# A change to a kernel

A Trainium2 kernel in raw Bass. Each change is traced through the code before it is run; then its result is given, and at the end why.

## The inputs

From the reference program:

~~~python
kernel_name = 'mk_gnn_preln_d2_gnn_r8_e4c010'
~~~

The reference program's inputs, by name, type and shape:

~~~text
x: float32 [2500, 256]
src: int32 [40000]
dst: int32 [40000]
edge_attr_128: float32 [40000, 128]
edge_attr_64: float32 [40000, 64]
L0_gnn_W1: float32 [256, 256]
L0_gnn_att_src1: float32 [4, 64]
L0_gnn_att_dst1: float32 [4, 64]
L0_gnn_b1: float32 [256]
L0_gnn_W2: float32 [256, 256]
L0_gnn_att_src2: float32 [1, 256]
L0_gnn_att_dst2: float32 [1, 256]
L0_gnn_b2: float32 [256]
L1_gnn_W_node: float32 [256, 128]
L1_gnn_b_node: float32 [128]
L1_gnn_W_edge: float32 [128, 128]
L1_gnn_b_edge: float32 [128]
L1_gnn_W_dist: float32 [64, 128]
L1_gnn_b_dist: float32 [128]
L1_gnn_W_comb: float32 [256, 256]
~~~

## The kernel

This version passes the check below. Parts that the changes do not touch are left out, as marked.

~~~python
from contextlib import ExitStack
import concourse.bass as bass
from concourse import mybir
FP32 = mybir.dt.float32
BF16 = mybir.dt.bfloat16
I32 = mybir.dt.int32
ALU = mybir.AluOpType
ACT = mybir.ActivationFunctionType
AX_X = mybir.AxisListType.X
P = 128
N, E = 2500, 40000
D = 256
HID = 128
DE, DC = 128, 64
NT = (N + P - 1) // P
NPAD = NT * P
NLAST = N - (NT - 1) * P
TE = 125
ET = E // TE
KR = 4
ER = ET // KR
EC = KR * TE
STEPS = ET + NT
VC = 4
VP = STEPS // VC
RING = 20
SUM_LAG = 3
LIST = 10
LOAD = 12
# ... lines 30 to 35 stand in the diff
DIV_MUL = -(-(1 << DIV_SHIFT) // NB)
NEG = -1.0e38
SKIP = 1 << 20
SLOPE = 0.2
EPS = 1e-5
def bcast(ap, dims):
    return bass.AP(tensor=ap.tensor, offset=ap.offset, ap=[ap.ap[0], *dims])
def backwards(ap):
    step, n = ap.ap[-1]
    return bass.AP(tensor=ap.tensor, offset=ap.offset + step * (n - 1), ap=[*ap.ap[:-1], [-step, n]])
def chain(eng, sem):
    count = [0]
    def link(ins):
        count[0] += 1
        ins.then_inc(sem, 1)
        eng.wait_ge(sem, count[0])
    return link
class Kernel:
    def __init__(self, nc, ctx):
        self.nc, self.ctx = nc, ctx
        self.sems = []
    def sb(self, name, shape, dt=FP32, ctx=None):
        return (ctx or self.ctx).enter_context(self.nc.sbuf_tensor(name, shape, dt))
    def ps(self, name, shape, dt=FP32, ctx=None):
        return (ctx or self.ctx).enter_context(self.nc.psum_tensor(name, shape, dt))
    def sem(self, name):
        self.sems.append(self.nc.alloc_semaphore(name=name))
        return self.sems[-1]
# ... lines 64 to 67 left out
    def dram(self, name, shape, dt=FP32):
        return self.nc.dram_tensor(name, shape, dt).ap()
def keep_for_all(k):
    k.x = k.sb("x_nodes", [P, NT, D])
    k.nodes = k.sb("nodes", [P, NT, D + 4])
    k.ident = k.sb("ident", [P, P])
# ... lines 74 to 79 stand in the diff
    k.stop_rev = k.sb("stop_rev", [ER, EC])
    k.stop = k.sb("stop", [ER, EC])
    k.row_stop_rev = k.sb("row_stop_rev", [4, ER])
    k.row_stop = k.sb("row_stop", [4, ER])
    k.row_first = k.sb("row_first", [ER, 1], I32)
    k.step_tile_p = k.sb("step_tile_p", [VP, VC], I32)
    k.edge_tile = k.sb("edge_tile", [1, STEPS // LIST, LOAD], I32)
    k.node_tile_before = k.sb("node_tile_before", [1, STEPS // LIST + 1, LOAD], I32)
    k.step_src = k.sb("step_src", [TE, STEPS], I32)
    k.step_dst = k.sb("step_dst", [TE, STEPS])
    k.start_at = k.sb("start_at", [P, NT], I32)
    k.start_rev = k.sb("start_rev", [P, NT], I32)
    k.w1 = k.sb("w1_ext", [P, 2, D + 8])
    k.w2 = k.sb("w2_ext", [P, 2, D + 2])
    k.wn = k.sb("w_node", [P, 2, HID])
    k.b1 = k.sb("b1_cols", [P, 2])
    k.b2 = k.sb("b2_row", [P, D])
    k.bn = k.sb("bn_row", [P, HID])
    k.w_edge_comb = k.sb("w_edge_comb", [DE, D])
    k.w_comb1 = k.sb("w_comb1", [HID, D])
# ... lines 100 to 117 stand in the diff
    step_i = sb("step_i", [VP, VC], I32)
    step_f = sb("step_f", [VP, VC])
    room = k.mask_b[0:ER, :, :].rearrange("p t b -> p (t b)").bitcast(I32)
    dst_i, src_i, prev_i, next_i, src_b, src_bf = (room[:, i * EC:(i + 1) * EC] for i in range(6))
    src_bf = src_bf.bitcast(FP32)
    dst_f = sb("dst_f", [ER, EC])
    src_f = sb("src_f", [ER, EC])
    next_f = sb("next_f", [ER, EC])
    src_a = sb("src_a", [ER, EC], BF16)
    src_bt = sb("src_bt", [TE, ET])
# ... lines 128 to 130 left out
    passed = sb("passed", [ER, KR, STEPS], BF16)
    ones_b = sb("ones_b", [P, 1], BF16)
    below = k.nodes[0:ER, :, :].rearrange("p i c -> p (i c)").bitcast(BF16)[:, 0:KR * NPAD].rearrange(
# ... lines 134 to 140 left out
    rows = iota_f[:, 0:NT * TE].rearrange("p (i q) -> p i q", q=TE)
    cmp = k.nodes[:, :, :].rearrange("p i c -> p (i c)")[:, 0:NT * TE].rearrange("p (i q) -> p i q", q=TE)
# ... lines 143 to 145 left out
    tab_f = sb("tab_f", [1, 2, STEPS + SUM_LAG])
# ... lines 147 to 149 left out
    ps_t = k.ps("prep_t", [TE, KR, P], FP32, tmp)
    ps_r = k.ps("prep_r", [ER, 512], FP32, tmp)
    ps_s = k.ps("prep_s", [P, 512], FP32, tmp)
# ... lines 153 to 161 left out
    a_out = k.sem("a_out")
    a_in = [k.sem(f"a_in{i}") for i in range(4)]
# ... lines 164 to 184 left out
    def _(pool):
        link = chain(pool, pool_chain)
        pool.iota(part_i[:, :], [[0, 1]], base=0, channel_multiplier=1).then_inc(consts, 1)
# ... lines 188 to 204 left out
        for c in range(VC):
            at = bass.IndirectOffsetOnAxis(ap=k.step_tile_p[:, c:c + 1], axis=0)
            pool.indirect_dma_start(src_v[:, c, :], None, k.src_rows, at, bounds_check=ET - 1,
                                    oob_is_err=False).then_inc(step_rows, 16)
            pool.indirect_dma_start(dst_v[:, c, :], None, k.dst_rows, at, bounds_check=ET - 1,
                                    oob_is_err=False).then_inc(step_rows, 16)
        pool.wait_ge(tile_idx, 1)
        for i in range(NT):
            pool.indirect_dma_start(rows[:, i, :], None, k.dst_rows,
                                    bass.IndirectOffsetOnAxis(ap=node_row[:, i:i + 1], axis=0),
                                    bounds_check=ET - 1, oob_is_err=False).then_inc(rows_in, 16)
    @block.sync
    def _(sp):
# ... lines 218 to 220 left out
        sp.dma_start(prev_i[0:1, 1:EC], dst[0:EC - 1].rearrange("(a n) -> a n", a=1)).then_inc(edges_in, 16)
        sp.dma_start(prev_i[1:ER, :], dst[EC - 1:E - 1].rearrange("(p j) -> p j", j=EC)).then_inc(edges_in, 16)
        sp.dma_start(next_i[0:ER - 1, :], dst[1:E - EC + 1].rearrange("(p j) -> p j", j=EC)).then_inc(edges_in, 16)
        sp.dma_start(next_i[ER - 1:ER, 0:EC - 1],
                     dst[E - EC + 1:E].rearrange("(a n) -> a n", a=1)).then_inc(edges_in, 16)
        sp.wait_ge(rows_ready, 2)
# ... lines 227 to 240 stand in the diff
            cols = EC * width
            for c in range(0, cols, 500):
                sp.dma_start(flat[:, c:c + 500], zeros[:, 0:500]).then_inc(zero_out, 16)
    @block.tensor
    def _(pe):
        pe.wait_ge(consts, 8)
        pe.wait_ge(passed_ready, 1)
        for c in range(KR):
            pe.matmul(ps_r[0:1, 0:STEPS], ones_b[0:ER, :], passed[:, c, :], start=c == 0, stop=c == KR - 1)
# ... lines 250 to 289 left out
    def _(dve):
        link = chain(dve, dve_chain)
# ... lines 292 to 302 left out
        dve.tensor_copy(src_a[:, :], src_b[:, :]).then_inc(a_ready, 1)
# ... lines 304 to 310 left out
        for c in range(KR):
            last = dve.tensor_scalar(passed[:, c, :], iota_f[0:ER, 0:STEPS], key_f[:, c:c + 1], None, ALU.is_gt)
# ... lines 313 to 318 left out
        link(dve.tensor_tensor(k.keep[:, :], prev_i[:, :], dst_i[:, :], ALU.is_equal))
        link(dve.tensor_tensor(next_f[:, :], next_i[:, :], dst_i[:, :], ALU.is_equal))
        dve.tensor_scalar(k.stop[:, :], k.keep[:, :], -1.0, -NEG, ALU.add, ALU.mult)
        link(dve.tensor_reduce(rowflag[:, 0:1], next_f[:, :], AX_X, ALU.min))
        link(dve.tensor_reduce(rowflag[:, 1:2], k.keep[:, :], AX_X, ALU.min))
# ... lines 324 to 330 stand in the diff
        link(dve.tensor_copy(k.step_tile_p[:, :], ps_s[0:VP, 0:VC]))
        dve.sem_inc(step_idx, 1)
        link(dve.tensor_tensor(win[:, :], step_f[:, :], ps_s[0:VP, 0:VC], ALU.subtract))
        link(dve.tensor_scalar(win[:, :], win[:, :], float(NT - 1), float(P), ALU.min, ALU.mult))
        link(dve.memset(tab_f[:, :, :], 0.0))
        link(dve.tensor_scalar(tab_f[:, 0, 0:STEPS], ps_r[0:1, 0:STEPS], float(ET - 1), None, ALU.min))
        link(dve.tensor_tensor(tab_f[:, 1, SUM_LAG:STEPS + SUM_LAG], iota_f[0:1, 0:STEPS], tab_f[:, 0, 0:STEPS], ALU.subtract))
        link(dve.tensor_scalar(tab_f[:, 1, :], tab_f[:, 1, :], float(NT - 1), None, ALU.min))
        dve.tensor_copy(k.edge_tile[:, :, 0:LIST], tab_f[:, 0, 0:STEPS].rearrange("a (i s) -> a i s", s=LIST))
        dve.tensor_copy(k.node_tile_before[:, STEPS // LIST, 0:SUM_LAG], tab_f[:, 1, STEPS:STEPS + SUM_LAG])
        dve.tensor_copy(k.node_tile_before[:, 0:STEPS // LIST, 0:LIST], tab_f[:, 1, 0:STEPS].rearrange("a (i s) -> a i s", s=LIST))
        dve.wait_ge(tiles_ready, 1)
        link(dve.tensor_scalar(node_tile_f[:, :], ps_n[:, 0:NT], float(ET - 1), None, ALU.min))
# ... lines 344 to 353 left out
        dve.tensor_scalar(k.stop_rev[:, :], ps_r[:, 0:EC], -1.0, -NEG, ALU.add, ALU.mult)
        dve.tensor_copy(k.row_stop_rev[:, :], ps_s[0:4, 128:128 + ER])
        dve.tensor_copy(k.row_stop[:, :], ps_s[0:4, 256:256 + ER]).then_inc(tr_used, 1)
    def rest_vector(dve):
        link = links[0]
# ... lines 359 to 363 left out
        for c in range(VC):
            last = dve.tensor_copy(k.step_src[:, c * VP:(c + 1) * VP], ps_t[:, c, 0:VP])
# ... lines 366 to 372 left out
        link(dve.tensor_tensor(cmp[:, :, :], rows[:, :, :], node_b, ALU.is_lt))
        link(dve.tensor_reduce(count[:, :], cmp[:, :, :], AX_X, ALU.add))
        link(dve.tensor_tensor(cmp[:, :, :], rows[:, :, :], node_b, ALU.is_equal))
# ... lines 376 to 380 left out
        link(dve.tensor_scalar(count[:, :], node_tile[:, :], float(2 * EC), float(EC - 1), ALU.mult, ALU.add))
# ... lines 382 to 384 left out
        for i in range(4):
            dve.wait_ge(a_in[i], 16)
    def masks(dve, v):
        share = bass.ds(v * (ET // NT), ET // NT)
# ... lines 389 to 395 stand in the diff
        @block.gpsimd
        def _(pool):
            pool.wait_ge(start_ready, 1)
            pool.wait_ge(zero_out, 16 * 10)
    k.tile_idx = tile_idx
    return rest, masks
def at_least(eng, sem, value):
    if not isinstance(value, int) or value > 0:
        eng.wait_ge(sem, value)
def rolled(eng, n, body):
    body(0)
    with eng.Fori(1, n - 1) as it:
        body(it)
    body(n - 1)
def rolled_with(eng, n, upto, body):
    body(0, True)
    with eng.Fori(1, min(upto, n - 1)) as it:
        body(it, True)
    for it in range(upto, n - 1):
        body(it, False)
    body(n - 1, upto >= n)
def step_list(eng, regs, table, i, n):
    eng.load(regs, table[0:1, bass.ds(i, 1), 0:len(regs)].rearrange("a i s -> a (i s)"))
    return [eng.snap(r, min_val=0, max_val=n - 1) for r in regs]
def load_weights(k, block, tmp, bank, x, w1, att_s1, att_d1, b1, w2, att_s2, att_d2, b2, w_node, b_node, w_edge, b_edge,
                 w_dist, b_dist, w_comb):
    nc = k.nc
    H, C = att_s1.shape
    att = k.sb("att", [P, 4, D], FP32, tmp)
    prod = k.sb("att_prod", [P, 2, D], FP32, tmp)
    we = k.sb("w_edge", [DE, HID], FP32, tmp)
    wet = k.sb("w_edge_t", [HID, DE], FP32, tmp)
    wc2 = k.sb("w_comb2", [HID, D], FP32, tmp)
    be = k.sb("b_edge", [HID, 1], FP32, tmp)
    rest = k.sb("bias_rest", [DC + 1, D], FP32, tmp)
    part = k.sb("bias_part", [DC + 1, D], BF16, tmp)
# ... lines 432 to 441 left out
        return bass.AP(tensor=ap.tensor, offset=ap.offset, ap=[[0, P], [1, n]])
    @block.scalar
    def _(act):
# ... lines 445 to 453 left out
        act.dma_start(k.w1[:, :, 0:D], w1.rearrange("(c p) n -> p c n", p=P)).then_inc(loaded, 16)
        act.dma_start(k.w2[:, :, 0:D], w2.rearrange("(c p) n -> p c n", p=P)).then_inc(loaded, 16)
# ... lines 456 to 463 left out
    def fold_tensor(pe):
        pe.wait_ge(loaded, 16 * 19)
        pe.wait_ge(k.tile_idx, 1)
        pe.transpose(pt[:, 0:DE], we[:, :], k.ident[:, :]).then_inc(turned, 1)
# ... lines 468 to 473 left out
        link = chain(dve, dve_chain)
# ... lines 475 to 478 left out
    def fold_vector(dve):
        link = links[0]
# ... lines 481 to 487 left out
        dve.tensor_copy(wet[:, :], pt[:, 0:DE]).then_inc(turned_out, 1)
# ... lines 489 to 501 left out
def project_nodes(k, name, block, tmp, x_in, sums_in, w, heads, table, table_dram, alpha, bias=None,
                  spread_out=None, between=None, alongside=None):
# ... lines 504 to 530 left out
    width = table.shape[2]
    links = []
    @block.vector
    def _(dve):
        link = chain(dve, dve_chain)
# ... lines 536 to 538 left out
        if norm:
            def stat(it):
                for s in range(2):
# ... lines 542 to 547 left out
                    dve.bn_stats(stats[:, tile, :].rearrange("p a c -> p (a c)"),
                                 x_in[:, tile, :].rearrange("p a c -> p (a c)")).then_inc(stat_chain, 1)
            def add_sums(v):
                tile = bass.ds(v, 1)
                to = x_in[:, tile, :].rearrange("p a c -> p (a c)")
# ... lines 553 to 571 left out
    def _(pool):
        for i in range(NT if heads else 0):
            pool.wait_ge(out_ready, i + 1)
            pool.indirect_dma_start(k.spread[heads], bass.IndirectOffsetOnAxis(ap=k.start_at[:, i:i + 1], axis=0),
                                    alpha[:, i, :], None, bounds_check=E - 1,
                                    oob_is_err=False).then_inc(spread_out, 16)
    @block.sync
    def _(sp):
        view = table_dram.rearrange("(i p) c -> p i c", p=P)
        for i in range(0, NT, CH):
            sp.wait_ge(out_ready, i + CH)
            sp.dma_start(view[:, i:i + CH, :], table[:, i:i + CH, :]).then_inc(stored, 16)
        if heads:
            sp.dma_start(k.alpha_dram[heads].rearrange("(i p) c -> p i c", p=P),
                         alpha[:, :, :]).then_inc(stored, 16)
# ... lines 587 to 617 left out
    def _(pe):
# ... lines 619 to 631 left out
        def body(it):
            for s in range(2):
                v = 2 * it + s
                if not isinstance(v, int) or v + 1 < NT:
# ... lines 636 to 639 left out
    def _(dve):
        link = links[0]
        def keep(v, s):
            dve.wait_ge(projected, v + 1)
            tile = bass.ds(v, 1)
            to = table[:, tile, :].rearrange("p a c -> p (a c)")
            if heads:
                dve.tensor_copy(to.rearrange("p (h c) -> p h c", h=heads)[:, :, D // heads], ones[:, :])
                dve.tensor_copy(to.rearrange("p (h c) -> p h c", h=heads)[:, :, 0:D // heads],
                                ps_o[s][:, 0:D].rearrange("p (h c) -> p h c", h=heads))
                dve.tensor_copy(alpha[:, tile, :].rearrange("p a c -> p (a c)"),
                                ps_o[s][:, D:D + 2 * heads]).then_inc(out_ready, 1)
            else:
                dve.tensor_tensor(to, ps_o[s][:, :], bias[:, :], ALU.add).then_inc(out_ready, 1)
        def scale(v, s):
            at_least(dve, h_turned, v - 1)
            tile = bass.ds(v, 1)
            sums = x_in[:, tile, :].rearrange("p a (h c) -> p (a h) c", h=sums_in)[:, :, 0:D // sums_in]
            dve.tensor_tensor(h[:, s, :].rearrange("p (h c) -> p h c", h=sums_in), sums,
                              bcast(inv[:, tile, :], [[1, sums_in], [0, D // sums_in]]), ALU.mult
                              ).then_inc(h_ready, 1)
        if not norm:
            link(dve.reciprocal(inv[:, :, :], x_in.rearrange("p i (h c) -> p i h c", h=sums_in)[:, :, :, D // sums_in]))
            scale(0, 0)
            scale(1, 1)
        def body(it):
            for s in range(2):
                v = 2 * it + s
                if not norm and (not isinstance(v, int) or v + 2 < NT):
                    scale(v + 2, s)
                if alongside:
# ... lines 671 to 677 stand in the diff
    groups = ET // G
    PICKS = 4
    alpha_dram = k.alpha_dram[H]
    spread = k.spread[H]
    max_rev = k.dram(name + "max_rev", [E, H])
    ex_rows = k.dram(name + "ex_rows", [ET, H * TE])
    outer = ExitStack()
    with outer:
        as_t = k.sb(name + "as_t", [TE, ET, H], FP32, outer)
        turns = k.sb(name + "turns", [P, 2, H * EC], FP32, outer)
        sparse = turns[0:ER, :, :].rearrange("p a n -> p (a n)").rearrange("p (j c) -> p j c", c=W)
        first = k.sb(name + "first", [ER, W], FP32, outer)
# ... lines 690 to 692 left out
        with inner:
            parts = k.sb(name + "parts", [NA, 3, H, NB], BF16, inner)
            room = k.x[:, 0:NT - 1, :].rearrange("p i c -> p (i c)")
            used = PICKS * G * H * NB
            picked = room[0:TE, 0:used].rearrange("p (s g h b) -> p s g h b", s=PICKS, g=G, h=H)
            tab = room[0:NA, used:used + NB * W].rearrange("p (b w) -> p b w", w=W)
            rest = room[0:NA, used + NB * W:used + NB * W + H * NB].rearrange("p (h b) -> p h b", h=H)
            staged = k.sb(name + "staged", [NA, PICKS, G * TE + P - TE], BF16, inner)
            ps = [k.ps(f"{name}pick{i}", [P, G, H, NB], FP32, inner) for i in range(PICKS)]
# ... lines 702 to 705 left out
            staged_ready = k.sem(name + "staged_ready")
            staged_odd = k.sem(name + "staged_odd")
# ... lines 708 to 711 left out
            def _(sp):
                sp.dma_start(tab[:, :, :], alpha_dram[0:N, :].rearrange("(a b) h -> a b h", b=NB)).then_inc(tab_in, 16)
                sp.wait_ge(spread_out, 16 * NT)
                sp.dma_start(sparse, spread.rearrange("(p j) c -> p j c", j=EC)).then_inc(sparse_in, 16)
            @block.vector
            def _(dve):
# ... lines 718 to 724 left out
                def body(it):
                    for s in range(PICKS):
                        g = PICKS * it + s
                        dve.wait_ge(rows_read, g + 1)
                        at_least(dve, summed, g + 1 - PICKS)
                        mask = bcast(k.mask_b[:, bass.ds(g * G, G), :], [[NB, G], [0, H], [1, NB]])
                        dve.tensor_tensor(picked[:, s, :, :, :], ps[s][0:TE, :, :, :], mask, ALU.mult).then_inc(masked, 1)
                        if not isinstance(g, int) or g > 0:
                            add_up(g - 1, (s - 1) % PICKS)
                        if H == 1 and s % 2 == 1 and (not isinstance(g, int) or g + PICKS < groups):
                            stage(g + PICKS, s)
                def stage(g, s):
                    dve.tensor_copy(staged[:, s, 0:G * TE], k.onehot_a[:, bass.ds(g * (G * TE), G * TE)]
                                    ).then_inc(staged_odd, 1)
# ... lines 739 to 741 left out
                def add_up(g, s):
                    dve.wait_ge(masked, g + 1)
                    dve.tensor_reduce(as_t[:, bass.ds(g * G, G), :], picked[:, s, :, :, :], AX_X,
# ... lines 745 to 748 left out
            def _(act):
                def body(it):
                    for s in range(0, PICKS, 2 if H == 1 else 1):
                        g = PICKS * it + s
                        at_least(act, rows_read, g + 1 - PICKS)
                        act.activation(staged[:, s, 0:G * TE], k.onehot_a[:, bass.ds(g * (G * TE), G * TE)],
                                       ACT.Copy).then_inc(staged_ready, 1)
                rolled(act, groups // PICKS, body)
            @block.gpsimd
            def _(pool):
                pool.memset(staged[:, :, G * TE:], 0.0).then_inc(ends_preset, 1)
# ... lines 760 to 769 stand in the diff
                pe.wait_ge(ends_preset, 1)
                def body(it):
                    for s in range(PICKS):
                        g = PICKS * it + s
                        if H > 1:
                            pe.wait_ge(staged_ready, g + 1)
                        else:
                            pe.wait_ge((staged_ready, staged_odd)[s % 2], PICKS // 2 * it + s // 2 + 1)
                        at_least(pe, masked, g + 1 - PICKS)
                        for j in range(G):
                            for n in range(3):
                                last = pe.matmul(ps[s][:, j, :, :], staged[:, s, j * TE:j * TE + P],
# ... lines 782 to 784 left out
        tmp = outer
# ... lines 786 to 788 left out
        full = k.x[0:ER, 0:NT - 1, :].rearrange("p i c -> p (i c)")[:, 0:W * EC].rearrange("p (w j) -> p w j", w=W)
# ... lines 790 to 798 left out
        rev = [k.ps(f"{name}rev{i}", [P, 512], FP32, tmp) for i in range(H)]
        fwd = [k.ps(f"{name}fwd{i}", [P, 512], FP32, tmp) for i in range(H)]
        small_r, small_f = fwd[H - 1], rev[0]
        def sem(n):
            return k.sem(name + n)
# ... lines 804 to 814 left out
        def _(sp):
            sp.wait_ge(max_ready, 1)
            sp.dma_start(max_rev.rearrange("(p j) h -> p j h", j=EC), max_rows[:, :, :]).then_inc(max_out, 16)
            sp.wait_ge(ex_ready, 1)
            to = ex_rows.rearrange("(p c) (h q) -> p h c q", c=KR, h=H)
            for h in range(H):
# ... lines 821 to 826 stand in the diff
                pool.indirect_dma_start(node_max[:, i, :], None, max_rev,
                                        bass.IndirectOffsetOnAxis(ap=k.start_rev[:, i:i + 1], axis=0),
                                        bounds_check=E - 1, oob_is_err=False).then_inc(max_in, 16)
            pool.wait_ge(ex_preset, 1)
            pool.wait_ge(ex_out, 16 * H)
            for c in range(VC):
                pool.indirect_dma_start(ex_v[:, c, :, :].rearrange("p h q -> p (h q)"), None, ex_rows,
                                        bass.IndirectOffsetOnAxis(ap=k.step_tile_p[:, c:c + 1], axis=0),
                                        bounds_check=ET - 1, oob_is_err=False).then_inc(ex_in, 16)
# ... lines 836 to 879 left out
        def _(dve):
# ... lines 881 to 894 left out
            dve.tensor_copy(local[:, 0, :], max_rows[:, EC - 1, :]).then_inc(local_ready, 1)
# ... lines 896 to 914 left out
            link(dve.tensor_tensor_scan(F[:, H - 1, :], k.stop[:, :], fwd[H - 1][0:ER, 0:EC], NEG, ALU.add, ALU.max))
            dve.tensor_copy(local[:, 1, :], F[:, :, EC - 1]).then_inc(local_f_ready, 1)
# ... lines 917 to 922 left out
            for h in range(H):
                last = dve.tensor_tensor_scan(F[:, h, :], k.stop[:, :], fwd[h][0:ER, 0:EC], carry[:, 1, h:h + 1],
# ... lines 925 to 931 left out
            for h in range(H):
                dve.tensor_tensor(score[:, h, :], fwd[h][0:ER, 0:EC], own_d[:, h, :], ALU.add).then_inc(fwd_used, 1)
# ... lines 934 to 940 left out
            link(dve.tensor_tensor(node_max[:, :, :], node_max[:, :, :], alpha[:, :, 0:H], ALU.max))
            dve.tensor_tensor(self_e[:, :, :], alpha[:, :, 0:H], alpha[:, :, H:W], ALU.add)
            link(dve.tensor_tensor(node_max[:, :, :], node_max[:, :, :], alpha[:, :, H:W], ALU.add))
# ... lines 944 to 947 left out
            for h in range(H):
                loop = table[:, :, h * (D // H + 1):(h + 1) * (D // H + 1)]
                dve.tensor_tensor(loop, loop, bcast(self_x[:, :, h], [[H, NT], [0, D // H + 1]]), ALU.mult)
            for h in range(H):
# ... lines 952 to 958 stand in the diff
    LAST = STEPS - 1
    AHEAD = 8
    iters = tiles // PER_ITER
    tmp = ExitStack()
    with tmp:
        def sb(n, shape, dt=FP32):
            return k.sb(name + n, shape, dt, tmp)
        def sem(n):
            return k.sem(name + n)
        idx = sb("idx", [TE, RING], I32)
# ... lines 969 to 975 stand in the diff
        attrs_t = sb("attrs_t", [DE, 2, 2, P])
        parts = sb("parts", [P, 2, GROUP, D + HID])
        ps_t = [k.ps(f"{name}turn{i}", [DE, 2, P], FP32, tmp) for i in range(2)]
        ps_p = [k.ps(f"{name}part{i}", [P, D + HID], FP32, tmp) for i in range(2)]
        idx_ready = sem("idx_ready")
        msg_ready = sem("msg_ready")
# ... lines 982 to 986 left out
        x_in = sem("x_in")
        attrs_in = [sem(f"attrs_in{g}") for g in range(2)]
        turned = sem("turned")
        turned_out = sem("turned_out")
        parts_made = sem("parts_made")
# ... lines 992 to 997 stand in the diff
                at_least(sp, turned, GROUP * (n - 1))
                at = bass.ds((first_tile + GROUP * n) * TE, GROUP * TE)
                sp.dma_start(attrs[:, g, 0, :, :], k.ea[at, :].rearrange("(t p) c -> p t c", p=TE)
# ... lines 1001 to 1003 left out
            def store(n, g):
                sp.wait_ge(parts_ready, GROUP * (n + 1))
                at = bass.ds((first_tile + GROUP * n) * P, GROUP * P)
# ... lines 1007 to 1011 left out
            if first_tile > 0:
                sp.dma_start(k.x[:, 0:NT - 1, :], k.x_dram[0:(NT - 1) * P, :].rearrange("(i p) c -> p i c", p=P)
                             ).then_inc(x_in, 16)
            def body(it):
                for g in range(2):
                    n = 2 * it + g
# ... lines 1018 to 1024 stand in the diff
                sp.wait_ge(x_in, 16)
# ... lines 1026 to 1032 stand in the diff
                at_least(act, parts_made, u - 1)
                act.activation(attrs_t[:, j % 2, :, 0:TE], ps_t[j % 2][:, :, 0:TE], ACT.Copy).then_inc(turned_out, 1)
            def copy_parts(u, j, it):
                act.wait_ge(parts_made, u + 1)
                if j % GROUP == 0:
# ... lines 1038 to 1049 stand in the diff
                        copy_turned(u, j)
                    elif with_tiles:
                        copy_parts(u, j, it)
            body(0, True)
            with act.Fori(1, min(iters, STEPS // RING - 2)) as it:
                body(it, True)
            for it in range(min(iters, STEPS // RING - 2), STEPS // RING):
                body(it, it < iters)
# ... lines 1058 to 1071 stand in the diff
            def turn(u, j, it):
                pe.wait_ge(attrs_in[j // GROUP], 32 * it + 32)
                at_least(pe, turned_out, u - 1)
                for n in range(2):
                    last = pe.transpose(ps_t[j % 2][:, n, 0:TE], attrs[:, j // GROUP, n, j % GROUP, :],
                                        k.ident[0:TE, 0:TE])
                last.then_inc(turned, 1)
            def products(u, j):
                pe.wait_ge(turned_out, u + 1)
                at_least(pe, parts_ready, u - 1)
# ... lines 1082 to 1086 left out
            def body(it, with_tiles):
                for s in range(RING):
                    v, b = RING * it + s, s % SUMS
                    u, j = PER_ITER * it + s // 2, s // 2
                    if with_tiles and s % 2 == 0:
# ... lines 1092 to 1100 stand in the diff
            rolled_with(pe, STEPS // RING, iters, body)
        @block.vector
        def _(dve):
            regs = [dve.alloc_register(f"{name}tile{s}") for s in range(LIST)]
# ... lines 1105 to 1110 left out
            def add(v, b, at):
                dve.wait_ge(summed, v + 1)
                at_least(dve, added, v)
                to = acc[:, at, :].rearrange("p a c -> p (a c)")
                dve.tensor_tensor(to, ps[b][:, :], to, ALU.add).then_inc(added, 1)
            def body(it):
                for s in range(RING):
                    if s % LIST == 0:
                        before = step_list(dve, regs, k.node_tile_before, RING // LIST * it + s // LIST, NT)
                    v, b = RING * it + s, s % SUMS
# ... lines 1121 to 1129 stand in the diff
                        dve.tensor_scalar(onehot[:, b, :], k.iota_n[0:TE, :], k.step_dst[:, step],
                                          step_ex[:, step, :].rearrange("p a c -> p (a c)"), ALU.is_equal,
                                          ALU.mult).then_inc(msg_ready, 1)
                    if not isinstance(v, int) or v >= SUM_LAG:
                        add(v - SUM_LAG, (s - SUM_LAG) % SUMS, bass.ds(before[s % LIST], 1))
                    if first_tile > 0 and isinstance(v, int) and v >= STEPS - NT:
                        i = v - (STEPS - NT)
                        dve.wait_ge(x_in, 16)
                        dve.tensor_tensor(k.x[:, i, :], k.x[:, i, :], k.b2[:, :], ALU.add)
            rolled(dve, STEPS // RING, body)
# ... lines 1140 to 1146 stand in the diff
    with outer:
        table = k.nodes[:, :, 0:width]
        alpha = k.sb(name + "alpha", [P, NT, 2 * H], FP32, outer)
        table_dram = k.dram(name + "table_dram", [NPAD, width])
        spread_out = k.sem(name + "spread_out")
# ... lines 1152 to 1158 stand in the diff
                fold_weights = load_weights(k, block, tmp, bank, x, *weights)
                finish_edges, masks = prepare_edges(k, block, tmp, bank, src, dst)
                fold_weights()
# ... lines 1162 to 1171 stand in the diff
    acc = k.nodes[:, :, 0:D]
    LAST = STEPS - 1
    AHEAD = 8
    MSGS = 4
    FEW = 5
    tmp = ExitStack()
    with tmp:
        def sb(name, shape, dt=FP32):
            return k.sb("e_" + name, shape, dt, tmp)
        def sem(name):
            return k.sem("e_" + name)
# ... lines 1183 to 1188 left out
        onehot = sb("onehot", [TE, MSGS, P])
        msg = sb("msg", [TE, MSGS, D])
        square = parts[:, :, :].rearrange("p s c -> p (s c)")[:, 0:NT * D].rearrange("p (i c) -> p i c", c=D)
        norm = sb("norm", [P, NT])
        ps_t = [k.ps(f"e_turn{i}", [HID, P], FP32, tmp) for i in range(2)]
        ps_z = [k.ps(f"e_z{i}", [TE, D], FP32, tmp) for i in range(2)]
        ps_s = [k.ps(f"e_sum{i}", [P, D], FP32, tmp) for i in range(4)]
        idx_ready = sem("idx_ready")
# ... lines 1197 to 1204 left out
        msg_ready = sem("msg_ready")
# ... lines 1206 to 1212 left out
        done = sem("done")
# ... lines 1214 to 1216 left out
        def _(sp):
            regs = [sp.alloc_register(f"e_edge_tile{s}") for s in range(LIST)]
            def body(it):
                for s in range(RING):
                    if s % LIST == 0:
                        tiles = step_list(sp, regs, k.edge_tile, RING // LIST * it + s // LIST, ET)
# ... lines 1223 to 1226 left out
            for i in range(0, NT, FEW):
                whole = min(FEW, NT - 1 - i)
                sp.wait_ge(done, i + whole)
                sp.dma_start(out[i * P:(i + whole) * P, :].rearrange("(i p) c -> p i c", p=P),
                             k.x[:, i:i + whole, :]).then_inc(out_done, 16)
            sp.wait_ge(done, NT)
# ... lines 1233 to 1235 left out
        def _(pool):
# ... lines 1237 to 1240 left out
            with pool.Fori(1, STEPS // RING) as it:
                for s in range(RING):
                    v = RING * it + s
                    pool.wait_ge(idx_ready, v + 1 - RING)
# ... lines 1245 to 1250 left out
        def _(act):
            def index(v, s, landed):
                act.wait_ge(node_in[s], landed)
                act.activation(idx[:, s:s + 1], k.step_src[:, bass.ds(v, 1)], ACT.Copy).then_inc(idx_ready, 1)
# ... lines 1255 to 1258 left out
            def tanh(v, s):
                act.wait_ge(z_ready, v + 1)
                at_least(act, summed, v + 1 - MSGS)
                act.activation(msg[:, s % MSGS, :], z[:, s % 2, :], ACT.Tanh).then_inc(msg_ready, 1)
# ... lines 1263 to 1281 left out
            for i in range(0, NT, FEW):
                act.wait_ge(added, STEPS)
                act.activation(square[:, i:i + FEW, :], acc[:, i:i + FEW, :], ACT.Square).then_inc(square_ready, 1)
# ... lines 1285 to 1287 left out
        def _(pe):
# ... lines 1289 to 1297 left out
            def scatter(v, s):
                b = s % MSGS
                pe.wait_ge(msg_ready, v + 1)
                pe.wait_ge(onehot_ready, v + 1)
                at_least(pe, added, v + 1 - MSGS)
                pe.matmul(ps_s[b][:, :], onehot[:, b, :], msg[:, b, :], start=True, stop=True).then_inc(summed, 1)
# ... lines 1304 to 1316 left out
        def _(dve):
# ... lines 1318 to 1331 left out
            def place(v, s):
                at_least(dve, summed, v + 1 - MSGS)
                dve.tensor_scalar(onehot[:, s % MSGS, :], k.iota_n[0:TE, :], k.step_dst[:, bass.ds(v, 1)], None,
                                  ALU.is_equal).then_inc(onehot_ready, 1)
            def add(v, s, at):
                dve.wait_ge(summed, v + 1)
                at_least(dve, added, v)
                to = acc[:, at, :].rearrange("p a c -> p (a c)")
                dve.tensor_tensor(to, ps_s[s % MSGS][:, :], to, ALU.add).then_inc(added, 1)
            gate(0, 0, 0)
            gate(1, 1, 0)
            def body(it):
                for s in range(RING):
# ... lines 1345 to 1347 left out
                    if not isinstance(v, int) or v + 2 <= LAST:
# ... lines 1349 to 1351 left out
                    if not isinstance(v, int) or v >= SUM_LAG:
                        add(v - SUM_LAG, (s - SUM_LAG) % RING, bass.ds(before[s % LIST], 1))
            rolled(dve, STEPS // RING, body)
            before = step_list(dve, regs[0:SUM_LAG], k.node_tile_before, STEPS // LIST, NT)
            for v in range(STEPS - SUM_LAG, STEPS):
                add(v, v % RING, bass.ds(before[v + SUM_LAG - STEPS], 1))
            dve.wait_ge(added, STEPS)
# ... lines 1359 to 1365 left out
            for i in range(NT):
                dve.scalar_tensor_tensor(k.x[:, i, :], acc[:, i, :], norm[:, i:i + 1], k.x[:, i, :], ALU.mult,
                                         ALU.add).then_inc(done, 1)
def graph_kernel(nc, x, src, dst, edge_attr_128, edge_attr_64, w1, att_s1, att_d1, b1, w2, att_s2, att_d2, b2,
                 w_node, b_node, w_edge, b_edge, w_dist, b_dist, w_comb, out):
    with ExitStack() as ctx:
        k = Kernel(nc, ctx)
        k.alpha_dram = {4: k.dram("alpha4", [NPAD, 8]), 1: k.dram("alpha1", [NPAD, 2])}
        node_dram = k.dram("node_dram", [NPAD, HID])
        keep_for_all(k)
        inputs = (src, dst, x, w1, att_s1, att_d1, b1, w2, att_s2, att_d2, b2, w_node, b_node, w_edge, b_edge,
# ... lines 1377 to 1384 stand in the diff
            project_nodes(k, "c_", block, tmp, k.x, 1, k.wn, 0, k.nodes[:, :, 0:HID], node_dram, None, k.bn)
        edge_network(k, node_dram, out)
_INS = ['x', 'src', 'dst', 'edge_attr_128', 'edge_attr_64'] + ['L0_gnn_' + n for n in (
    'W1', 'att_src1', 'att_dst1', 'b1', 'W2', 'att_src2', 'att_dst2', 'b2')] + ['L1_gnn_' + n for n in (
        'W_node', 'b_node', 'W_edge', 'b_edge', 'W_dist', 'b_dist', 'W_comb')]
def kernel(**inputs):
# ... lines 1391 to 1396 left out
    for name in _INS:
        a = _np.ascontiguousarray(inputs[name])
# ... lines 1399 to 1404 left out
~~~

## The check

Each version is built for the chip and then run in the instruction-level simulator with its race detector on. The run must end, and the outputs must be finite and agree with the reference within bounds. A version can fail by a data race, a semaphore race, a deadlock, NaN or inf, wrong values, a read of memory that it has not written, or a refusal by the build. The simulator fills memory that was never written with NaN and refuses most reads of bytes that still belong to an earlier tile.

## Change 1, to the kernel above

~~~diff
--- before.py
+++ after.py
@@ -30,6 +30,9 @@
 GROUP = 5
 PER_ITER = 2 * GROUP
 FIRST_PART = ET // 2
+ATTRS = 2 * 2 * GROUP * 128
+EARLY_A, EARLY_B = 3, 1
+NOW_A, NOW_B = 38, 6
 NA = 125
 NB = N // NA
 DIV_SHIFT = 16
@@ -74,6 +77,7 @@
     k.mirror = k.sb("mirror", [P, P])
     k.iota_n = k.sb("iota_n", [P, P])
     k.no_node = k.sb("no_node", [P, 1])
+    k.part_f = k.sb("part_f", [P, 1])
     k.onehot_a = k.sb("onehot_a", [NA, E], BF16)
     k.mask_b = k.sb("mask_b", [TE, ET, NB], BF16)
     k.keep = k.sb("keep", [ER, EC])
@@ -100,18 +104,44 @@
     k.w_dist = k.sb("w_dist_ext", [DC + 1, HID])
     k.bias3 = k.sb("bias3", [DC + 1, D], BF16)
     k.ones3 = k.sb("ones3", [DC + 1, P], BF16)
+def load_a(k, eng, column, n):
+    part = k.src_a_row.rearrange("p j -> (p j)")[bass.ds(column, n)]
+    return eng.dma_start(k.onehot_a[:, bass.ds(column, n)],
+                         bass.AP(tensor=part.tensor, offset=part.offset, ap=[[0, NA], [1, n]]))
+class Rows:
+    def __init__(self, k, name, width, early, first_column, ctx):
+        self.early = [(j + 1) * RING // early - 1 for j in range(early)]
+        self.slot = {s: n for n, s in enumerate(s for s in range(RING) if s not in self.early)}
+        self.ring = k.sb(name + "ring", [TE, RING - early, width], FP32, ctx)
+        self.n = STEPS // RING * early
+        self.first_column, self.columns = first_column, 2 * width
+        self.kept = k.onehot_a[0:TE, first_column:first_column + self.columns * self.n].bitcast(FP32).rearrange(
+            "p (s c) -> p s c", c=width)
+        self.ring_ready = [k.sem(f"{name}ring_ready{n}") for n in range(RING - early)]
+        self.kept_ready = k.sem(name + "kept_ready")
+    def end_column(self, n):
+        return self.first_column + self.columns * n
+    def keep(self, k, pool, table_dram, n):
+        v = n // len(self.early) * RING + self.early[n % len(self.early)]
+        pool.indirect_dma_start(self.kept[:, n, :], None, table_dram,
+                                bass.IndirectOffsetOnAxis(ap=k.step_src[:, v:v + 1], axis=0)
+                                ).then_inc(self.kept_ready, 16)
+    def of(self, it, s):
+        if s in self.slot:
+            return self.ring[:, self.slot[s], :]
+        n = len(self.early) * it + self.early.index(s)
+        return self.kept[:, bass.ds(n, 1), :].rearrange("p a c -> p (a c)")
 def prepare_edges(k, block, tmp, bank, src, dst):
     nc = k.nc
     k.dst_rows = k.dram("dst_rows", [ET, TE])
     k.src_rows = k.dram("src_rows", [ET, TE])
-    src_a_row = k.dram("src_a_row", [ER, EC], BF16)
+    k.src_a_row = k.dram("src_a_row", [ER, EC], BF16)
     k.spread = {4: k.dram("spread4", [E, 8]), 1: k.dram("spread1", [E, 2])}
     def sb(name, shape, dt=FP32):
         return k.sb(name, shape, dt, tmp)
     iota_i = sb("iota_i", [P, NPAD], I32)
     iota_f = iota_i[:, :].bitcast(FP32)
     part_i = sb("part_i", [P, 1], I32)
-    part_f = sb("part_f", [P, 1])
     node_i = sb("node_i", [P, NT], I32)
     node_f = sb("node_f", [P, NT])
     tile_i = sb("tile_i", [ER, KR], I32)
@@ -227,14 +257,10 @@
         sp.dma_start(k.dst_rows.rearrange("(p c) q -> p (c q)", c=KR), dst_f[:, :]).then_inc(rows_out, 16)
         sp.dma_start(k.src_rows.rearrange("(p c) q -> p (c q)", c=KR), src_f[:, :]).then_inc(rows_out, 16)
         sp.wait_ge(a_ready, 1)
-        sp.dma_start(src_a_row, src_a[:, :]).then_inc(a_out, 16)
+        sp.dma_start(k.src_a_row, src_a[:, :]).then_inc(a_out, 16)
         sp.wait_ge(a_out, 16)
-        whole = src_a_row.rearrange("p j -> (p j)").rearrange("(a n) -> a n", a=4)
         for i in range(4):
-            part = whole[i:i + 1, :]
-            sp.dma_start(k.onehot_a[:, i * (E // 4):(i + 1) * (E // 4)],
-                         bass.AP(tensor=part.tensor, offset=part.offset, ap=[[0, NA], [1, E // 4]])
-                         ).then_inc(a_in[i], 16)
+            load_a(k, sp, i * (E // 4), E // 4).then_inc(a_in[i], 16)
         sp.wait_ge(zero_ready, 1)
         for width, at in ((8, k.spread[4]), (2, k.spread[1])):
             flat = at.rearrange("(p j) c -> p (j c)", p=ER)
@@ -324,7 +350,7 @@
         dve.tensor_scalar(rowflag4[:, :, :], bcast(rowflag[:, :], [[1, 2], [0, 4]]), -1.0, -NEG, ALU.add,
                           ALU.mult).then_inc(flag_ready, 1)
         link(dve.tensor_copy(k.row_first[:, :], dst_i[:, 0:1]))
-        link(dve.tensor_copy(part_f[:, :], part_i[:, :]))
+        link(dve.tensor_copy(k.part_f[:, :], part_i[:, :]))
         link(dve.tensor_copy(node_f[:, :], node_i[:, :]))
         link(dve.tensor_copy(step_f[:, :], step_i[:, :]))
         dve.wait_ge(steps_ready, 1)
@@ -389,7 +415,7 @@
         dve.tensor_tensor(k.mask_b[:, share, :], bcast(k.iota_n[0:TE, 0:NB], [[0, ET // NT], [1, NB]]),
                           bcast(src_bt[:, share], [[1, ET // NT], [0, NB]]), ALU.is_equal)
         part = k.onehot_a[:, bass.ds(v * (E // NT), E // NT)]
-        dve.tensor_scalar(part, part, part_f[0:NA, :], None, ALU.is_equal)
+        dve.tensor_scalar(part, part, k.part_f[0:NA, :], None, ALU.is_equal)
     def rest():
         block.tensor(rest_tensor)
         block.vector(rest_vector)
@@ -671,7 +697,7 @@
                     alongside(dve, v)
                 keep(v, s)
         rolled(dve, NT // 2, body)
-def edge_weights(k, name, H, alpha, table, step_ex, table_dram, got, got_ready, spread_out):
+def edge_weights(k, name, H, alpha, table, step_ex, table_dram, rows, kept_now, spread_out):
     nc = k.nc
     W = 2 * H
     G = 400 // (H * NB)
@@ -760,10 +786,18 @@
                 pool.indirect_dma_start(first[:, :], None, alpha_dram,
                                         bass.IndirectOffsetOnAxis(ap=k.row_first[:, :], axis=0)
                                         ).then_inc(first_in, 16)
-                for s in range(RING):
-                    pool.indirect_dma_start(got[:, s, :], None, table_dram,
+                for s, n in rows.slot.items():
+                    pool.indirect_dma_start(rows.ring[:, n, :], None, table_dram,
                                             bass.IndirectOffsetOnAxis(ap=k.step_src[:, s:s + 1], axis=0)
-                                            ).then_inc(got_ready[s], 16)
+                                            ).then_inc(rows.ring_ready[n], 16)
+                for n in range(kept_now):
+                    read = -(-rows.end_column(n + 1) // (G * TE))
+                    if H > 1:
+                        pool.wait_ge(staged_ready, read)
+                    else:
+                        pool.wait_ge(staged_ready, (read + 1) // 2)
+                        at_least(pool, staged_odd, read // 2)
+                    rows.keep(k, pool, table_dram, n)
             @block.tensor
             def _(pe):
                 pe.wait_ge(split, 6)
@@ -821,6 +855,8 @@
                 sp.dma_start(to[:, h], ex[:, h, :].rearrange("p (c q) -> p c q", c=KR)).then_inc(ex_out, 16)
         @block.gpsimd
         def _(pool):
+            for n in range(kept_now, rows.n):
+                rows.keep(k, pool, table_dram, n)
             pool.wait_ge(max_preset, 1)
             pool.wait_ge(max_out, 16)
             for i in range(NT):
@@ -952,7 +988,7 @@
                 dve.wait_ge(ex_turned, h + 1)
                 last = dve.tensor_copy(step_ex[:, :, h], fwd[h][0:TE, 0:STEPS])
             last.then_inc(ex_used, 1)
-def sum_messages(k, name, H, table_dram, acc, step_ex, got, got_ready, first_tile, tiles):
+def sum_messages(k, name, H, table_dram, acc, step_ex, rows, first_tile, tiles):
     nc = k.nc
     cols = D + H
     SUMS = 4
@@ -969,7 +1005,7 @@
         onehot = sb("onehot", [TE, SUMS, P])
         msg = sb("msg", [TE, SUMS, cols]) if H > 1 else None
         ps = [k.ps(f"{name}sum{i}", [P, cols], FP32, tmp) for i in range(SUMS)]
-        words = 2 * 2 * GROUP * DE
+        words = ATTRS
         room = (k.x[0:TE, 0:NT - 1, :].rearrange("p i c -> p (i c)")[:, 0:words] if first_tile == 0 else
                 k.onehot_a[0:TE, 0:2 * words].bitcast(FP32))
         attrs = room.rearrange("p (g n t c) -> p g n t c", g=2, n=2, t=GROUP)
@@ -992,6 +1028,11 @@
         parts_ready = sem("parts_ready")
         parts_out = [sem(f"parts_out{g}") for g in range(2)]
         block = tmp.enter_context(nc.Block())
+        def wait_rows(eng, it, s):
+            if s in rows.slot:
+                eng.wait_ge(rows.ring_ready[rows.slot[s]], 16 * it + 16)
+            elif isinstance(it, int) and it == 0:
+                eng.wait_ge(rows.kept_ready, 16 * rows.n)
         @block.sync
         def _(sp):
             def load(n, g):
@@ -1018,7 +1059,16 @@
                     store(n, g)
                     if not isinstance(n, int) or n + 2 < 2 * iters:
                         load(n + 2, g)
+                if first_tile == 0 and (not isinstance(it, int) or it > 0):
+                    restore(it)
+            def restore(it):
+                sp.wait_ge(msg_ready, RING * it)
+                n = len(rows.early) * rows.columns
+                load_a(k, sp, (it - 1) * n, n).then_inc(k.a_again, 16)
             rolled(sp, iters, body)
+            if first_tile == 0:
+                for it in range(iters, STEPS // RING + 1):
+                    restore(it)
             for g in range(2):
                 sp.wait_ge(parts_out[g], 16 * iters)
             if first_tile > 0:
@@ -1026,7 +1076,7 @@
         @block.scalar
         def _(act):
             def index(v, s, landed):
-                act.wait_ge(got_ready[s], landed)
+                act.wait_ge(rows.ring_ready[rows.slot[s]], landed)
                 act.activation(idx[:, s:s + 1], k.step_src[:, bass.ds(v, 1)], ACT.Copy).then_inc(idx_ready, 1)
             def copy_turned(u, j):
                 act.wait_ge(turned, u + 1)
@@ -1038,12 +1088,13 @@
                     at_least(act, parts_out[j // GROUP], 16 * it)
                 act.activation(parts[:, j // GROUP, j % GROUP, :], ps_p[j % 2][:, :], ACT.Copy).then_inc(parts_ready, 1)
             for s in range(AHEAD):
-                index(RING + s, s, 16)
+                if s in rows.slot:
+                    index(RING + s, s, 16)
             def body(it, with_tiles):
                 for s in range(RING):
                     v = RING * it + s
                     to = (s + AHEAD) % RING
-                    if not isinstance(v, int) or v + AHEAD + RING <= LAST:
+                    if to in rows.slot and (not isinstance(v, int) or v + AHEAD + RING <= LAST):
                         index(v + AHEAD + RING, to, 16 * it + 16 * (1 + (s + AHEAD) // RING))
                     u, j = PER_ITER * it + s // 2, s // 2
                     if with_tiles and s % 2 == 0:
@@ -1058,14 +1109,14 @@
         @block.gpsimd
         def _(pool):
             with pool.Fori(1, STEPS // RING) as it:
-                for s in range(RING):
+                for s, n in rows.slot.items():
                     v = RING * it + s
-                    pool.wait_ge(idx_ready, v + 1 - RING)
+                    pool.wait_ge(idx_ready, len(rows.slot) * (it - 1) + n + 1)
                     pool.wait_ge(msg_ready if H > 1 else summed, v + 1 - RING)
                     pool.sem_inc(gathers_begun, 1)
-                    pool.indirect_dma_start(got[:, s, :], None, table_dram,
+                    pool.indirect_dma_start(rows.ring[:, n, :], None, table_dram,
                                             bass.IndirectOffsetOnAxis(ap=idx[:, s:s + 1], axis=0)
-                                            ).then_inc(got_ready[s], 16)
+                                            ).then_inc(rows.ring_ready[n], 16)
         @block.tensor
         def _(pe):
             pe.wait_ge(preset, 3)
@@ -1092,9 +1143,9 @@
                         turn(u, j, it)
                     pe.wait_ge(msg_ready, v + 1)
                     if H == 1:
-                        pe.wait_ge(got_ready[s], 16 * it + 16)
+                        wait_rows(pe, it, s)
                     at_least(pe, added, v + 1 - SUMS)
-                    pe.matmul(ps[b][:, :], onehot[:, b, :], msg[:, b, :] if H > 1 else got[:, s, :],
+                    pe.matmul(ps[b][:, :], onehot[:, b, :], msg[:, b, :] if H > 1 else rows.of(it, s),
                               start=True, stop=True).then_inc(summed, 1)
                     if with_tiles and s % 2 == 1:
                         products(u, j)
@@ -1121,9 +1172,9 @@
                     step = bass.ds(v, 1)
                     if H > 1:
                         dve.tensor_scalar(onehot[:, b, :], k.iota_n[0:TE, :], k.step_dst[:, step], None, ALU.is_equal)
-                        dve.wait_ge(got_ready[s], 16 * it + 16)
+                        wait_rows(dve, it, s)
                         dve.tensor_tensor(msg[:, b, :].rearrange("p (h c) -> p h c", h=H),
-                                          got[:, s, :].rearrange("p (h c) -> p h c", h=H),
+                                          rows.of(it, s).rearrange("p (h c) -> p h c", h=H),
                                           bcast(step_ex[:, step, :], [[1, H], [0, D // H + 1]]),
                                           ALU.mult).then_inc(msg_ready, 1)
                     else:
@@ -1140,7 +1191,19 @@
             before = step_list(dve, regs[0:SUM_LAG], k.node_tile_before, STEPS // LIST, NT)
             for v in range(STEPS - SUM_LAG, STEPS):
                 add(v, v % SUMS, bass.ds(before[v + SUM_LAG - STEPS], 1))
-def attention_layer(k, name, H, x_in, sums_in, w, first_tile, tiles, inputs=None):
+def compare_again(k, restored):
+    n = restored // NT
+    loads = STEPS // RING
+    def share(dve, v):
+        if isinstance(v, int) and v == 0:
+            dve.wait_ge(k.a_again, 16 * (loads - 1))
+        if isinstance(v, int) and v > 1:
+            dve.wait_ge(k.a_again, 16 * loads)
+        part = k.onehot_a[:, bass.ds(v * n, n)]
+        dve.tensor_scalar(part, part, k.part_f[0:NA, :], None, ALU.is_equal)
+    return share
+def attention_layer(k, name, H, x_in, sums_in, w, first_tile, tiles, early, kept_now, inputs=None,
+                    alongside=None):
     nc = k.nc
     width = D + H
     outer = ExitStack()
@@ -1152,7 +1215,7 @@
         tmp = ExitStack()
         with tmp:
             block = tmp.enter_context(nc.Block())
-            finish_edges = masks = None
+            finish_edges, masks = None, alongside
             if inputs:
                 bank = k.ps("prep_bank", [P, 512], FP32, tmp)
                 src, dst, x, *weights = inputs
@@ -1162,10 +1225,11 @@
             project_nodes(k, name + "p_", block, tmp, x_in, sums_in, w, H, table, table_dram, alpha,
                           spread_out=spread_out, between=finish_edges, alongside=masks)
         step_ex = k.sb(name + "step_ex", [TE, STEPS, H], FP32, outer)
-        got = k.sb(name + "got", [TE, RING, width], FP32, outer)
-        got_ready = [k.sem(f"{name}got_ready{s}") for s in range(RING)]
-        edge_weights(k, name + "w_", H, alpha, table, step_ex, table_dram, got, got_ready, spread_out)
-        sum_messages(k, name + "s_", H, table_dram, table, step_ex, got, got_ready, first_tile, tiles)
+        rows = Rows(k, name, width, early, 0 if inputs else 2 * ATTRS, outer)
+        edge_weights(k, name + "w_", H, alpha, table, step_ex, table_dram, rows, kept_now, spread_out)
+        if inputs:
+            k.a_again = k.nc.alloc_semaphore(name="a_again")
+        sum_messages(k, name + "s_", H, table_dram, table, step_ex, rows, first_tile, tiles)
         k.free_sems()
 def edge_network(k, table_dram, out):
     nc = k.nc
@@ -1377,8 +1441,10 @@
                   w_dist, b_dist, w_comb)
         k.ea, k.ed, k.x_dram = edge_attr_128, edge_attr_64, x
         k.parts_dram = k.dram("parts_dram", [ET * P, D + HID])
-        attention_layer(k, "a", 4, k.x, 0, k.w1, 0, FIRST_PART, inputs)
-        attention_layer(k, "b", 1, k.nodes, 4, k.w2, FIRST_PART, ET - FIRST_PART)
+        restored = EARLY_A * STEPS // RING * 2 * (D + 4)
+        attention_layer(k, "a", 4, k.x, 0, k.w1, 0, FIRST_PART, EARLY_A, NOW_A, inputs)
+        attention_layer(k, "b", 1, k.nodes, 4, k.w2, FIRST_PART, ET - FIRST_PART, EARLY_B, NOW_B,
+                        alongside=compare_again(k, restored))
         tmp = ExitStack()
         with tmp:
             block = tmp.enter_context(nc.Block())
~~~

### Trace

1. The hunks in order.
- Constants: `ATTRS` = 2560, `EARLY_A, EARLY_B = 3, 1`, `NOW_A, NOW_B = 38, 6`.
- `part_f` becomes the kept tensor `k.part_f`.
- New `load_a` and `Rows`: a smaller `ring`, a `kept` area inside `k.onehot_a`, `ring_ready[n]`, `kept_ready`.
- `k.src_a_row` is kept in DRAM; the four loads go through `load_a`.
- The compares read `k.part_f`.
- `edge_weights`: ring gathers by slot, then `kept_now` gathers behind `staged_ready`/`staged_odd`; the others in its second block.
- `sum_messages`: `wait_rows`, `restore` on SP with `k.a_again`, fewer `index` calls, Pool counts by slot, operands from `rows.of`.
- `compare_again` runs as `alongside` in layer b. `attention_layer` builds `Rows` and allocates `a_again`.

2. Sizes. N=2500, NT=20, ET=320, STEPS=340, RING=20, so 17 rounds.
Layer a: `early` = [5, 12, 19], ring of 17 slots, `n` = 51, width 260, 520 bf16 columns each. `kept` covers columns 0 to 26520 of 40000; 26520 bf16 are 13260 fp32 = 51·260.
Layer b: `early` = [19], ring of 19, `n` = 17, width 257, 514 columns each, from 5120 to 13858. Its attributes use `k.onehot_a[0:TE, 0:2 * words]`, columns 0 to 5120, so the two areas touch without overlap. Byte starts are multiples of 4. The ring shrinks from 20800 to 17680 bytes in layer a, so space is not a concern.

3. Do the early gathers overwrite one-hot columns still to be staged? Layer a: G=5, G·TE=625. For n=37, `end_column(38)` = 19760, `read` = 32, and `pool.wait_ge(staged_ready, read)` leaves groups 0 to 31 staged, columns 0 to 20000. For n=0, `read` = 1.
Layer b: G=20, G·TE=2500. For n=5 the end is 8204, `read` = 4; `staged_ready` ≥ 2 covers groups 0 and 2, `staged_odd` ≥ 2 covers 1 and 3. The initial odd stages are in left-out lines.
Gathers 38 to 50 and 6 to 16 stand in the next block, after all staging. Nothing ahead of Pool's waits holds back the staging engines: its preset memset is issued first. This closes.

4. Are the kept rows landed before use? `wait_rows` at `it == 0`, s=5 waits `16 * rows.n` = 816 on `kept_ready`, which is all 51 gathers, so no partial count is used. Every later round on the same engine follows that wait. For layer b the PE waits for 272 at s=19. `rows.of` gives index 3·it + position, matching `keep`: n=4 yields v = 20+12 = 32 and `of(1, 12)` yields 3+1 = 4. A single dynamic slice followed by `rearrange` is also the form of `acc[:, at, :]`. Closed.

5. Index counts. The prologue makes indices for slots 0 to 7 except 5, that is 7. The body goes on in step order without the early ones, so step 20·it+s is number 17·(it-1)+slot+1. Pool waits exactly that. Round 1, s=6: slot 5, count 6; steps 20 to 24 and 26 make 6. Round 16, s=18: slot 16, count 272 = 17·16. ACT's last indexing is at v=311, for step 339, which is early and skipped; step 338 is indexed. Ring readiness reaches 16·17. Closed.

6. `pool.sem_inc(gathers_begun, 1)` now runs 272 times instead of 320 in layer a. No wait on it is among the printed lines, so this cannot be settled and carries no finding.

7. Restoration. `restore(it)` waits `msg_ready` ≥ 20·it and loads 1560 columns at (it-1)·1560. At it=1, rows 0 to 2 (columns 0 to 1560) were consumed in round 0. The calls are 1 to 15 from `rolled`, then 16 and 17: 17 loads, ending at 26520. SP has issued round it+1's attribute loads before it waits for `msg_ready` of round it-1, so no cycle arises there. The dynamic source offset is passed through `part.offset`, the form `bcast` uses on dynamic masks. `k.src_a_row` was written in preparation and is not reused. Closed.

8. Completion of the restoration. Each load does `then_inc(k.a_again, 16)` on one semaphore. Between loads SP waits only on `msg_ready`; no printed line makes a later load wait for an earlier one's `a_again`. `restore(16)` needs `msg_ready` 320 and `restore(17)` 340, so both can be in flight; the end of `sum_messages` on SP waits only `parts_out`.

9. The consumer: `loads` = 17. At v=0, `dve.wait_ge(k.a_again, 16 * (loads - 1))` asks for 256. At v=18 and 19 it asks for 272. Register values of v, 2 to 17, have no wait, and v=1 has none. The shares are 1326 columns; v=17 covers 22542 to 23868, while load 16 writes 23400 to 24960. So the shares up to v=17 need loads 1 to 16 in particular.

10. Does 256 mean loads 1 to 16? Total increments are 272, and sixteen of any seventeen loads make 256. The Trainium skill's DMA page states that completion is not FIFO per issuing engine, and that with two DMAs in flight sharing one semaphore a wait can pass before the earlier one has fully landed. Loads 1 to 15 plus 17, or partial engine counts of 16 and 17 together, meet 256 with load 16 outstanding.
Could a block boundary settle it? SP's arrival at a boundary is not the landing of a DMA it issued, and the author's own waits on `a_again` show these loads are meant to run on. SP has no printed wait for them.

11. The damage possible: v=17 compares columns 23400 to 23868 while load 16 may still write them. That would be unordered memory access as well, but it exists only because the wait at 256 is ambiguous. The earliest object is the wait itself, at v=0. Other printed partial waits avoid this: `a_in` has four semaphores, `ring_ready` one per slot, `parts_out` one per group, and `attrs_in[g]` has its next pair held back by `turned`.

12. Remaining places. `k.part_f` is written by the same copy as before and outlives preparation. Wait 272 for v=18 and 19 is the full count, so it is sound. `a_again` is allocated outside `k.sems`, so `free_sems` does not clear it under an in-flight load. The layer b compare ends before `edge_weights` stages.

13. Weighing: gather areas, counts and restored ranges agree. The fault that stands is the shared `a_again` waited for at 256 of 272 with two unordered loads behind it. An unseen `gathers_begun` wait is a lesser possibility, and data overlap at v=17 follows the same cause. The forecast is a semaphore race.

Verdict before the run: it fails with a semaphore race (chance of passing: 27 in 100).

### Result

The version failed with a semaphore race.

~~~text
SemaphoreRace: DVE (I-4452) waits for semaphore $201 a_again >= 256, which can be met by SP (I-2064) (incremented it to 16), SP (I-2064) (incremented it to 32), SP (I-2064) (incremented it to 48), SP (I-2064) (incremented it to 64), SP (I-2064) (incremented it to 80), SP (I-2064) (incremented it to 96), SP (I-2064) (incremented it to 112), SP (I-2064) (incremented it to 128), SP (I-2064) (incremented it to 144), SP (I-2064) (incremented it to 160), SP (I-2064) (incremented it to 176), SP (I-2064) (incremented it to 192), SP (I-2064) (incremented it to 208), SP (I-2064) (incremented it to 224), SP (I-2072) (incremented it to 240), SP (I-2074) (incremented it to 256) and also by SP (I-2064) (incremented it to 32), SP (I-2064) (incremented it to 48), SP (I-2064) (incremented it to 64), SP (I-2064) (incremented it to 80), SP (I-2064) (incremented it to 96), SP (I-2064) (incremented it to 112
~~~

## Trying a fix

Step 10 found this fault: I-4452 is the DVE's wait for `a_again >= 256`, I-2064, I-2072 and I-2074 are SP's first sixteen `restore` loads, and the cut tail begins another combination. The seventeenth load needs its own semaphore; no other printed wait shows the slip.

~~~diff
--- before.py
+++ after.py
@@ -1065,5 +1065,6 @@
                 sp.wait_ge(msg_ready, RING * it)
                 n = len(rows.early) * rows.columns
-                load_a(k, sp, (it - 1) * n, n).then_inc(k.a_again, 16)
+                last = isinstance(it, int) and it == STEPS // RING
+                load_a(k, sp, (it - 1) * n, n).then_inc(k.a_last if last else k.a_again, 16)
             rolled(sp, iters, body)
             if first_tile == 0:
@@ -1199,5 +1200,5 @@
             dve.wait_ge(k.a_again, 16 * (loads - 1))
         if isinstance(v, int) and v > 1:
-            dve.wait_ge(k.a_again, 16 * loads)
+            dve.wait_ge(k.a_last, 16)
         part = k.onehot_a[:, bass.ds(v * n, n)]
         dve.tensor_scalar(part, part, k.part_f[0:NA, :], None, ALU.is_equal)
@@ -1230,4 +1231,5 @@
         if inputs:
             k.a_again = k.nc.alloc_semaphore(name="a_again")
+            k.a_last = k.nc.alloc_semaphore(name="a_last")
         sum_messages(k, name + "s_", H, table_dram, table, step_ex, rows, first_tile, tiles)
         k.free_sems()
~~~

`a_again` now receives exactly 256, so the wait at v=0 needs all of loads 1 to 16, and `a_last` receives only 16 from load 17, waited for before share 18. One more semaphore is held: layer a then has 17 + 3 beside the old 20, so the count should fit. Later parts of layer b, with its kept rows and Pool counts, were perhaps never reached and may hide a second fault; their printed arithmetic agrees, so a pass is likelier. Chance of passing: 83 in 100.

The patched version passed the check.

The run confirms that `a_again`, left with sixteen loads, makes 256 a full total, that `a_last` covers load 17, and that the added semaphore fits. No fault showed in the later parts of layer b. It was not run on a chip. The patch cures the fault: load 17 may still be in flight at v=0, and no part of the change is given up. The printed lines show no further place to mend.

## Why change 1 failed

An increment that a wait for at least a count did not count, and whose amount could fill in for a counted one, is safe only when it is ordered after the wait or after the increments counted. The seventeenth load was ordered after neither. The DMA page agrees: completion is not FIFO per issuing engine, and DMAs in flight on one semaphore can fill each other's count. Before the change the four one-hot loads had `a_in[0]` to `a_in[3]`, one each, and no later load restored their columns.

A chip could be harmed. By the page's rule 125 partitions use 5 engines, so SP itself posts 11 of each 16 at once, and loads 16 and 17 could add 22 to 240 before either lands. The compare at v=17 reads columns of load 16. Not run.

The trace in hindsight. The forecast was right. Step 10 decided it, with steps 7 to 9 supplying the counts. Recounted, the areas (26520 and 13858), `read` (32 and 4), the index count (272) and the share of v=17 (22542 to 23868, against load 16's 23400 to 24960) all hold. One sentence of step 8 is false: between restoring loads 1 to 15 SP also waits on `parts_ready` in `store` and on `turned` in `load`, not only on `msg_ready`. It does not change the finding, since none of these waits is for an earlier load's `a_again`, and between loads 15, 16 and 17 the printed wait is on `msg_ready` alone.

Step 3 leaned on left-out initial odd stages, step 6 left open whether anything waits on `gathers_begun`, and step 12's claim on `free_sems` rests on left-out lines. The patched version keeps that code and passes, which settles those doubts for the simulator. The data overlap of step 11 is the same fault and is gone in the patched version.

To carry over. When a change splits a stream of DMAs on one semaphore so that a consumer waits for all but the last, check whether the last can be in flight with the others; if it can, the partial count names no particular loads. The last then needs its own semaphore, or must be ordered after the wait or after the increments that the wait counts, or the wait must ask for the full count.
